# A change to a kernel

A Trainium2 kernel in Tile for eight cores. Each change is traced through the code before it is run; then its result is given, and at the end why.

## The inputs

From the reference program:

~~~python
kernel_name = 'mk_xattn_ffn_d1_seqx_r4_8b3185'
~~~

The reference program's inputs, by name, type and shape, before any split over the cores:

~~~text
x: bfloat16 [4, 512, 512]
ctx_512: bfloat16 [4, 512, 128]
L0_xattn_q_norm_w: bfloat16 [512]
L0_xattn_k_norm_w: bfloat16 [128]
L0_xattn_w_out: bfloat16 [512, 512]
L0_ffn_w_router: bfloat16 [512, 128]
L0_ffn_w_gate: bfloat16 [512, 2048]
L0_ffn_w_up: bfloat16 [512, 2048]
L0_ffn_w_down: bfloat16 [256, 512]
L0_ffn_amplitudes: bfloat16 [128, 8, 2]
L0_ffn_expert_scale: bfloat16 [128]
L0_ffn_shared_w_gate: bfloat16 [512, 512]
L0_ffn_shared_w_up: bfloat16 [512, 512]
L0_ffn_shared_w_down: bfloat16 [512, 512]
~~~

## The kernel

This version passes the check below.

~~~python
from contextlib import ExitStack
import ml_dtypes
import numpy as np
import concourse.bass as bass
from concourse import mybir
from concourse.libnrt import PhysicalAddress, logical_to_physical_core_id
from concourse.replica_groups import get_dma_mask_from_physical
BF = mybir.dt.bfloat16
F32 = mybir.dt.float32
ALU = mybir.AluOpType
ACT = mybir.ActivationFunctionType
P = 128
GROUP = [list(range(8))]
E = mybir.EngineType
BOUND2 = 75.0**2
ARRIVAL = (0, 2, 1, 3)
def input_shard_spec():
    return {
        "x": (("core_a", "core_b"), None, None),
        "ctx_512": (("core_a", "core_b"), None, None),
    }
def _tables():
    inv = 1.0 / 10000.0 ** (np.arange(0, 32, 2, dtype=np.float32) / 32.0)
    f = np.outer(np.arange(512, dtype=np.float32), inv)
    cos = np.concatenate([np.cos(f), np.cos(f)], -1)
    sin = np.concatenate([-np.sin(f), np.sin(f)], -1)
    q = np.zeros((2, P, 257), np.float32)
    i = np.arange(64)
    for h in range(2):
        for j in range(2):
            t = 2 * (128 * j + np.arange(P)) + h
            q[h, :, j * 64 : j * 64 + 32] = cos[t]
            q[h, :, j * 64 + 32 : j * 64 + 64] = sin[t]
        q[h, :, 256] = 2 * np.arange(P) + h
        q[h, :, 128:192] = np.where(2 * i[None, :] + h >= np.arange(P)[:, None], 0.0, -1e30)
    k = np.zeros((P, 256 + 128), np.float32)
    for kt in range(4):
        t = 128 * kt + np.arange(P)
        k[:, kt * 64 : kt * 64 + 32] = cos[t]
        k[:, kt * 64 + 32 : kt * 64 + 64] = sin[t]
    k[:, 256:] = np.eye(P)
    return q.astype(ml_dtypes.bfloat16), k.astype(ml_dtypes.bfloat16)
def kernel(tc, ins, outs):
    nc = tc.nc
    V, S, G, T, SP = nc.vector, nc.scalar, nc.gpsimd, nc.tensor, nc.sync
    out = outs[0]
    qt_np, kt_np = _tables()
    qtab = nc.inline_tensor(qt_np, name="qtab")
    ktab = nc.inline_tensor(kt_np, name="ktab")
    itab = nc.inline_tensor(np.tile(np.arange(256, dtype=np.float32), (P, 1)).astype(ml_dtypes.bfloat16), name="itab")
    pid = SP.partition_id()
    par = pid & 1
    with (
        tc.tile_pool(name="const", bufs=1) as cst,
        tc.tile_pool(name="w", bufs=1) as wp,
        tc.tile_pool(name="work", bufs=2) as wk,
        tc.tile_pool(name="ps", bufs=2, space=bass.MemoryType.PSUM) as pp,
    ):
        ctx = cst.tile([P, 4, P], BF, name="ctx")
        S.dma_start(out=ctx[:], in_=ins["ctx_512"][0].rearrange("(k p) c -> p k c", p=P))
        wkn = cst.tile([P, P], BF, name="wkn")
        S.dma_start(out=wkn[:], in_=ins["L0_xattn_k_norm_w"][:].unsqueeze(0).to_broadcast([P, P]))
        kc = cst.tile([P, 384], BF, name="kc")
        S.dma_start(out=kc[:], in_=ktab[:, :])
        wq = cst.tile([P, 512], BF, name="wq")
        S.dma_start(out=wq[:], in_=ins["L0_xattn_q_norm_w"][:].unsqueeze(0).to_broadcast([P, 512]))
        x = cst.tile([P, 2, 512], BF, name="x")
        xv = ins["x"][0].rearrange("(j p two) c -> two p j c", two=2, p=P)
        for j in range(2):
            SP.dma_start(out=x[:, j], in_=xv[bass.ds(par, 1)].squeeze(0)[:, j])
        qc = cst.tile([P, 257], BF, name="qc")
        SP.dma_start(out=qc[:], in_=qtab[bass.ds(par, 1)].squeeze(0))
        wr = wp.tile([P, 4, P], BF, name="wr")
        SP.dma_start(out=wr[:], in_=ins["L0_ffn_w_router"].rearrange("(a p) c -> p a c", p=P))
        wo = wp.tile([P, 4, 512], BF, name="wo")
        SP.dma_start(out=wo[:], in_=ins["L0_xattn_w_out"].rearrange("(a p) c -> p a c", p=P))
        amp = cst.tile([P, 16], BF, name="amp")
        G.dma_start(out=amp[:], in_=ins["L0_ffn_amplitudes"].rearrange("e k t -> e (k t)"))
        esc = cst.tile([P, 1], BF, name="esc")
        G.dma_start(out=esc[:], in_=ins["L0_ffn_expert_scale"][:].unsqueeze(1))
        def wload(name, lo, hi, tname):
            t = wp.tile([P, 4, hi - lo], BF, name=tname)
            SP.dma_start(out=t[:], in_=ins[name].rearrange("(a p) c -> p a c", p=P)[:, :, lo:hi])
            return t
        sg = wload("L0_ffn_shared_w_gate", 0, 512, "sg")
        su = wload("L0_ffn_shared_w_up", 0, 512, "su")
        wg, wu = [], []
        for f in range(4):
            wg.append(wload("L0_ffn_w_gate", f * 512, f * 512 + 512, f"wg{f}"))
            wu.append(wload("L0_ffn_w_up", f * 512, f * 512 + 512, f"wu{f}"))
        sd = wp.tile([P, 4, 512], BF, name="sd")
        SP.dma_start(out=sd[:], in_=ins["L0_ffn_shared_w_down"].rearrange("(a p) c -> p a c", p=P))
        wd = wp.tile([P, 2, 512], BF, name="wd")
        SP.dma_start(out=wd[:], in_=ins["L0_ffn_w_down"].rearrange("(a p) c -> p a c", p=P))
        iot = cst.tile([P, 256], BF, name="iot")
        SP.dma_start(out=iot[:], in_=itab[:, :])
        ident = kc[:, 256:384]
        nhalf = cst.tile([P, 4], F32, name="nhalf")
        V.memset(nhalf[:], -0.5)
        va = cst.tile([P, 4, 4, 33], BF, name="va")
        V.memset(va[:, :, :, 32:33], 1.0)
        warm = cst.tile([P, 512], BF, name="warm")
        V.memset(warm[:], 0.0)
        ph = [cst.tile([P, 2, 4, P], BF, name=f"ph{i}") for i in range(2)]
        for t in ph:
            V.memset(t[:], 0.0)
        kss = cst.tile([P, 4], F32, name="kss")
        junk = wk.tile([P, 512], BF, name="junk")
        rk = cst.tile([P, 4], F32, name="rk")
        kw = wk.tile([P, 4, 4, 32], BF, name="kw")
        kr = cst.tile([P, 4, P], BF, name="kr")
        kT = cst.tile([P, 512], BF, name="kT")
        kcos = kc[:, 0:256].rearrange("p (k s d) -> p k s d", k=4, s=2)
        kn2 = cst.tile([P, 4], F32, name="kn2")
        junk2 = wk.tile([P, 512], BF, name="junk2")
        def rope(src, dst, cos, sin, tag, eng=V):
            a, b = src.shape[1], src.shape[2]
            t1 = wk.tile([P, a, b, 32], BF, name=f"r1{tag}")
            t2 = wk.tile([P, a, b, 32], BF, name=f"r2{tag}")
            V.tensor_tensor(t1[:], src[:], cos.unsqueeze(2).to_broadcast([P, a, b, 32]), ALU.mult)
            yield
            eng.tensor_tensor(t2[:, :, :, 0:16], src[:, :, :, 16:32], sin[:, :, 0:16].unsqueeze(2).to_broadcast([P, a, b, 16]), ALU.mult)
            eng.tensor_tensor(t2[:, :, :, 16:32], src[:, :, :, 0:16], sin[:, :, 16:32].unsqueeze(2).to_broadcast([P, a, b, 16]), ALU.mult)
            yield
            if a == 1:
                t1v, t2v = (t[:].rearrange("p a (g n) d -> p (a g) n d", g=4) for t in (t1, t2))
            else:
                t1v, t2v = t1[:], t2[:]
            V.tensor_tensor(dst, t1v, t2v, ALU.add)
        def key_rope():
            V.tensor_tensor(kw[:].rearrange("p a b c -> p a (b c)"), ctx[:], wkn[:].unsqueeze(1).to_broadcast([P, 4, P]), ALU.mult)
            for kt in range(4):
                S.activation(junk[:, kt * P : kt * P + P], ctx[:, kt, :], ACT.Square, scale=P**-0.5, accum_out=kss[:, kt : kt + 1])
            ropes = rope(kw, kr[:].rearrange("p a (b c) -> p a b c", b=4), kcos[:, :, 0, :], kcos[:, :, 1, :], "k", G)
            next(ropes)
            next(ropes)
            for kt in range(4):
                S.activation(junk2[:, 0:P], kw[:, kt].rearrange("p b c -> p (b c)"), ACT.Square, accum_out=kn2[:, kt : kt + 1])
            yield
            for _ in ropes:
                pass
            kps = pp.tile([P, 512], BF, name="kps", tag="f", bufs=4)
            for kt in range(4):
                T.transpose(kps[:, kt * P : kt * P + P], kr[:, kt, :], ident)
            S.copy(kT[:], kps[:])
            yield
        def key_scale():
            V.tensor_scalar(kss[:], kss[:], 1e-5, 32.0, ALU.add, ALU.mult)
            G.tensor_tensor(rk[:], kss[:], nhalf[:], ALU.pow)
        qT = [cst.tile([P, 4, P], BF, name=f"qT{j}") for j in range(2)]
        def query(j):
            st = wk.tile([P, 6], F32, name="st")
            mv = wk.tile([P, 2], F32, name="mv")
            V.bn_stats(st[:], x[:, j, :])
            V.bn_aggr(mv[:], st[:])
            rq = wk.tile([P, 1], F32, name="rq")
            vv = wk.tile([P, 1], F32, name="vv")
            V.tensor_scalar(vv[:], mv[:, 1:2], 1.0 + 1e-5, 1e-10, ALU.mult, ALU.add)
            G.tensor_tensor(rq[:], vv[:], nhalf[:, 0:1], ALU.pow)
            yield
            qw = wk.tile([P, 1, 16, 32], BF, name="qw")
            V.scalar_tensor_tensor(qw[:].rearrange("p a b c -> p (a b c)"), x[:, j, :], mv[:, 0:1], wq[:], ALU.subtract, ALU.mult)
            qr = wk.tile([P, 4, 4, 32], BF, name="qr")
            qtb = qc[:, j * 64 : j * 64 + 64].rearrange("p (a s d) -> p a s d", a=1, s=2)
            ropes = rope(qw, qr[:].rearrange("p n g d -> p g n d"), qtb[:, :, 0, :], qtb[:, :, 1, :], "q")
            next(ropes)
            next(ropes)
            dg = wk.tile([P, P], BF, name="dg")
            V.tensor_scalar(dg[:], ident, rq[:], None, ALU.mult)
            for _ in ropes:
                pass
            yield
            qps = pp.tile([P, 512], F32, name="qps", tag="f", bufs=4)
            for n in range(4):
                T.matmul(qps[:, n * P : n * P + P], lhsT=qr[:, n].rearrange("p g d -> p (g d)"), rhs=dg[:], start=True, stop=True)
            yield
            (S.copy if j == 0 else V.tensor_copy)(qT[j][:].rearrange("p a b -> p (a b)"), qps[:])
            yield
        def gram(j):
            for n in range(4):
                T.matmul(gps_[:, j, :], lhsT=qT[j][:, n, :], rhs=qT[j][:, n, :], start=(n == 0), stop=(n == 3))
        mask = qc[:, 128:256]
        def fill(n):
            wps = pp.tile([P, 512], F32, name="wps", tag="f", bufs=4)
            for _ in range(n):
                T.matmul(wps[:], lhsT=warm[:, 0:P], rhs=warm[:], start=True, stop=True)
        def causal(j, kt, filler=True):
            sp = sps.tile([P, 2, 512], F32, name="sp", tag="s")
            w = 64 if kt == 2 * j + 1 else 128
            if kt >= 2 * j:
                for gi in range(2):
                    T.matmul(sp[:, gi, 0 : 4 * w], lhsT=ident, rhs=mask[:, 0:w].unsqueeze(1).to_broadcast([P, 4, w]), start=True, stop=False)
            elif filler:
                T.matmul(sp[:, 0, :], lhsT=warm[:, 0:P], rhs=warm[:], start=True, stop=True)
            return sp
        def products(j, kt, gp, sp=None, filler=True):
            w = 64 if kt == 2 * j + 1 else 128
            sp = sp or causal(j, kt, filler)
            for gi in range(2):
                g = 2 * gp + gi
                r = slice(32 * g, 32 * g + 32)
                T.matmul(
                    sp[:, gi, 0 : 4 * w],
                    lhsT=kT[r, kt * P : kt * P + P],
                    rhs=qT[j][r, :, P - w : P],
                    start=kt < 2 * j,
                    stop=True,
                )
            return sp
        def exps(j, kt, gp, sp):
            half = kt == 2 * j + 1
            w = 64 if half else 128
            pt = ph[gp] if half else wk.tile([P, 2, 4, P], BF, name="pt", bufs=4)
            S.activation(
                pt[:, :, :, P - w : P],
                sp[:, :, 0 : 4 * w].rearrange("p a (n q) -> p a n q", n=4),
                ACT.Exp,
                scale=rk[:, kt : kt + 1],
            )
            return pt
        def scores(j, kt, gp, sp=None, filler=True):
            return exps(j, kt, gp, products(j, kt, gp, sp, filler))
        def av_tiles():
            return [pp.tile([P, 8, 33], F32, name="av", tag="f", bufs=4) for _ in range(2)]
        def values(j, kt, gp, pt, av):
            for gi in range(2):
                for n in range(4):
                    T.matmul(
                        av[gp][:, gi * 4 + n, :],
                        lhsT=pt[:, gi, n, :],
                        rhs=va[:, kt, 2 * gp + gi, :],
                        start=(kt == 0 and gi == 0 and n == 0),
                        stop=(kt == 2 * j + 1 and gi == 1 and n == 3),
                        skip_group_check=True,
                    )
        def normalised(gp, av, ao):
            rec = wk.tile([P, 8], F32, name="rec")
            V.reciprocal(rec[:], av[gp][:, :, 32])
            V.tensor_tensor(
                ao[:, gp * 256 : gp * 256 + 256].rearrange("p (h d) -> p h d", h=8),
                av[gp][:, :, 0:32],
                rec[:].unsqueeze(2).to_broadcast([P, 8, 32]),
                ALU.mult,
            )
        def transposed(src, nblk, name, eng=None):
            tp = pp.tile([P, 512], BF, name="tp", tag="f", bufs=4)
            for b in range(nblk):
                T.transpose(tp[:, b * P : b * P + P], src[:, b * P : b * P + P], ident)
            dst = wk.tile([P, nblk, P], BF, name=name)
            (eng or S.copy)(dst[:].rearrange("p a b -> p (a b)"), tp[:, 0 : nblk * P])
            return dst
        def w_out_transposed(dst, cts=range(4)):
            for c in cts[::2]:
                wps = pp.tile([P, 2, 512], BF, name="wps", tag="f", bufs=4)
                for i in range(2):
                    for a in range(4):
                        T.transpose(wps[:, i, a * P : a * P + P], wo[:, a, (c + i) * P : (c + i) * P + P], ident)
                yield
                V.tensor_copy(dst[:, c : c + 2, :], wps[:])
        woT = wp.tile([P, 4, 512], BF, name="woT")
        def careful_attention():
            krs = wk.tile([P, 4, P], BF, name="krs", bufs=1)
            V.tensor_tensor(krs[:], kr[:], rk[:].unsqueeze(2).to_broadcast([P, 4, P]), ALU.mult)
            ksT = wk.tile([P, 512], BF, name="ksT", bufs=1)
            kp = pp.tile([P, 512], BF, name="kp", tag="f", bufs=4)
            for kt in range(4):
                T.transpose(kp[:, kt * P : kt * P + P], krs[:, kt, :], ident)
            S.copy(ksT[:], kp[:])
            tq = wk.tile([P, 1], F32, name="tq", bufs=1)
            V.tensor_copy(tq[:], qc[:, 256:257])
            pen = wk.tile([P, 256], F32, name="pen", bufs=1)
            V.tensor_scalar(pen[:], iot[:], tq[:], -1e30, ALU.is_gt, ALU.mult)
            aos = cst.tile([P, 2, 512], BF, name="aos")
            woS = wk.tile([P, 4, 512], BF, name="woS", bufs=1)
            for _ in w_out_transposed(woS):
                pass
            with tc.For_i(0, 4, 1, hint_engines=()) as n:
                for j in range(2):
                    L = 256 * j + 256
                    qn = wk.tile([P, P], BF, name="qn")
                    V.tensor_copy(qn[:], qT[j][:, bass.ds(n, 1), :].rearrange("p a q -> p (a q)"))
                    for g in range(4):
                        r = slice(32 * g, 32 * g + 32)
                        sp = pp.tile([P, 512], F32, name="ssp", tag="f", bufs=4)
                        T.matmul(sp[:, 0:L], lhsT=qn[r, :], rhs=ksT[r, 0:L], start=True, stop=True)
                        V.tensor_tensor(sp[:, L - 256 : L], sp[:, L - 256 : L], pen[:], ALU.add)
                        nm = wk.tile([P, 1], F32, name="snm")
                        V.tensor_reduce(nm[:], sp[:, 0:L], mybir.AxisListType.X, ALU.max, negate=True)
                        pr = wk.tile([P, 512], BF, name="spr")
                        dn = wk.tile([P, 1], F32, name="sdn")
                        S.activation(pr[:, 0:L], sp[:, 0:L], ACT.Exp, bias=nm[:], accum_out=dn[:])
                        V.reciprocal(dn[:], dn[:])
                        pT = transposed(pr, L // P, "spT")
                        op = pp.tile([P, 32], F32, name="sop", tag="f", bufs=4)
                        for kt in range(L // P):
                            T.matmul(op[:], lhsT=pT[:, kt, :], rhs=ctx[:, kt, g * 32 : g * 32 + 32], start=(kt == 0), stop=(kt == L // P - 1))
                        V.tensor_scalar(aos[:, j, bass.ds(n * 32 + g * 128, 32)], op[:], dn[:], None, ALU.mult)
            for j in range(2):
                aT = transposed(aos[:, j], 4, "aT")
                yp = pp.tile([P, 512], F32, name="syp", tag="f", bufs=4)
                for ct in range(4):
                    T.matmul(yp[:], lhsT=aT[:, ct, :], rhs=woS[:, ct, :], start=(ct == 0), stop=(ct == 3))
                V.tensor_tensor(x[:, j, :], yp[:], x[:, j, :], ALU.add)
                V.memset(qT[j][:], 0.0)
            V.memset(va[:, :, :, 0:32], 0.0)
            V.memset(ao0[:], 0.0)
            for t in pts:
                V.memset(t[:], 1.0)
            V.memset(s20[:], 0.0)
        def outproj_in(ao, eng):
            return transposed(ao, 4, "aT", eng)
        def residual(j):
            yp = pp.tile([P, 512], F32, name="yp", tag="f", bufs=4)
            T.matmul(yp[:], lhsT=ident, rhs=x[:, j, :], start=True, stop=False)
            return yp
        def outproj(yp, aT):
            for ct in range(4):
                T.matmul(yp[:], lhsT=aT[:, ct, :], rhs=woT[:, ct, :], start=False, stop=(ct == 3))
            st = wk.tile([P, 6], F32, name="st")
            mv = wk.tile([P, 2], F32, name="mv")
            V.bn_stats(st[:], yp[:])
            V.bn_aggr(mv[:], st[:])
            vv = wk.tile([P, 1], F32, name="vv")
            rs = wk.tile([P, 1], F32, name="rs")
            V.tensor_scalar(vv[:], mv[:, 1:2], 1e-5, None, ALU.add)
            G.tensor_tensor(rs[:], vv[:], nhalf[:, 0:1], ALU.pow)
            return yp, mv, rs
        def normed(yp, mv, rs):
            xn = wk.tile([P, 512], BF, name="xn2")
            V.tensor_scalar(xn[:], yp[:], mv[:, 0:1], rs[:], ALU.subtract, ALU.mult)
            return xn
        def mm4(ps, xT, w, c=slice(0, 512)):
            for ct in range(4):
                T.matmul(ps, lhsT=xT[:, ct, :], rhs=w[:, ct, c], start=(ct == 0), stop=(ct == 3))
        def router_logits(xT, exp=True):
            lp = pp.tile([P, P], F32, name="lp", tag="f", bufs=4)
            mm4(lp[:], xT, wr, slice(0, P))
            t8 = wk.tile([P, 8], F32, name="t8")
            V.max(t8[:], lp[:])
            nm = wk.tile([P, 1], F32, name="nm")
            V.tensor_scalar(nm[:], t8[:, 0:1], -1.0, None, ALU.mult)
            ee = wk.tile([P, P], F32, name="ee")
            zz = wk.tile([P, 1], F32, name="zz")
            if exp:
                S.activation(ee[:], lp[:], ACT.Exp, bias=nm[:], accum_out=zz[:])
            else:
                V.tensor_scalar(nm[:], nm[:], 0.5, None, ALU.mult)
                th = wk.tile([P, P], F32, name="th")
                S.activation(th[:], lp[:], ACT.Tanh, bias=nm[:], scale=0.5)
                dn = wk.tile([P, P], F32, name="dn")
                V.tensor_scalar(dn[:], th[:], -1.0, 1.0, ALU.mult, ALU.add)
                V.reciprocal(dn[:], dn[:])
                V.scalar_tensor_tensor(ee[:], th[:], 1.0, dn[:], ALU.add, ALU.mult, accum_out=zz[:])
            return lp, t8, ee, zz
        def router_top(lp, t8, ee, zz):
            em = wk.tile([P, P], BF, name="em")
            s4 = wk.tile([P, 1], F32, name="s4")
            V.scalar_tensor_tensor(em[:], lp[:], t8[:, 3:4], ee[:], ALU.is_ge, ALU.mult, accum_out=s4[:])
            V.scalar_tensor_tensor(zz[:], zz[:], 1e-8, s4[:], ALU.mult, ALU.add)
            V.reciprocal(zz[:], zz[:])
            return em, zz
        def router_mix(em, zz):
            emT = transposed(em, 1, "emT")
            cp = pp.tile([P, 8], F32, name="cp", tag="f", bufs=4)
            T.matmul(cp[:], lhsT=emT[:, 0, :], rhs=mix[:], start=True, stop=True)
            cc = wk.tile([P, 8], F32, name="cc")
            V.tensor_scalar(cc[:], cp[:], zz[:], None, ALU.mult)
            return cc
        class Ffn:
            def __init__(self, yp, xT):
                self.yp, self.xT, self.acc = yp, xT, None
            def gate(self, w):
                g = gps.tile([P, 512], F32, name="g", tag="g")
                mm4(g[:], self.xT, w)
                self.sl = wk.tile([P, 512], BF, name="sl")
                S.activation(self.sl[:], g[:], ACT.Silu)
            def shared_up(self):
                u = gps.tile([P, 512], F32, name="u", tag="g")
                mm4(u[:], self.xT, su)
                self.sh = wk.tile([P, 512], BF, name="sh")
                V.tensor_tensor(self.sh[:], u[:], self.sl[:], ALU.mult)
            def up(self, f, split=False):
                u = gps.tile([P, 512], F32, name="u", tag="g")
                us = [u, u]
                if split:
                    us[1] = gps.tile([P, 512], F32, name="u", tag="g")
                else:
                    mm4(u[:], self.xT, wu[f])
                pr = wk.tile([P, 512], BF, name="pr", bufs=3)
                for kk in range(2):
                    c = slice(kk * 256, kk * 256 + 256)
                    if split:
                        mm4(us[kk][:, c], self.xT, wu[f], c)
                    V.scalar_tensor_tensor(pr[:, c], us[kk][:, c], self.cc[:, 2 * f + kk : 2 * f + kk + 1], self.sl[:, c], ALU.mult, ALU.mult)
                if f in (0, 3):
                    self.acc, self.prev = pr, self.acc
                else:
                    na = wk.tile([P, 512], BF, name="acc")
                    V.tensor_tensor(na[:], self.acc[:], pr[:], ALU.add)
                    self.acc = na
            def shared_in(self):
                self.shT = transposed(self.sh, 4, "shT")
            def shared_down(self):
                for b in range(4):
                    T.matmul(self.yp[:], lhsT=self.shT[:, b, :], rhs=sd[:, b, :], start=False, stop=False, skip_group_check=True)
            def mix_in(self, src, first, last):
                if first:
                    self.mp = pp.tile([P, 2, P], F32, name="mp", tag="f", bufs=4)
                for kk in range(2):
                    for b in range(2):
                        o = kk * 256 + b * P
                        T.matmul(self.mp[:, b, :], lhsT=src[:, o : o + P], rhs=ident, start=(first and kk == 0 and b == 0), stop=(last and kk == 1 and b == 1), skip_group_check=True)
            def down(self):
                mxT = wk.tile([P, 2, P], BF, name="mxT")
                S.copy(mxT[:], self.mp[:])
                for b in range(2):
                    T.matmul(self.yp[:], lhsT=mxT[:, b, :], rhs=wd[:, b, :], start=False, stop=(b == 1), skip_group_check=True)
            def result(self):
                y = [wk.tile([P, 256], BF, name=f"y{i}") for i in range(2)]
                V.tensor_copy(y[0][:], self.yp[:, 0:256])
                S.copy(y[1][:], self.yp[:, 256:512])
                return y
        ov = out.rearrange("b (j p t) c -> j p b t c", j=2, t=2)
        every = [[cst.tile([P, 2, 512], BF, name=f"every{j}{b}") for b in range(4)] for j in range(2)]
        def route(src, dst):
            ps, pd = (logical_to_physical_core_id(c, 0) for c in (src, dst))
            pa = PhysicalAddress.from_phys(pd)
            return pa.pnc, pa.rid, get_dma_mask_from_physical(ps, pd)
        def gather(ys):
            slots = [t for e in every for t in e]
            with tc.collective(replica_groups=GROUP, shared_outs=[t[:] for t in slots], sems=8) as cc:
                for j, y in enumerate(ys):
                    for arm in tc.SwitchCoreId([E.Pool], n=128):
                        me, base = arm.logical, arm.logical - arm.logical % 8
                        if me == base:
                            if j == 0:
                                cc.wait_entry_barrier(synchronizes=[t[:] for t in slots])
                            for b in ARRIVAL:
                                total = sum(2 * route(base + r, base)[2].bit_count() for r in (2 * b, 2 * b + 1) if r)
                                cc.wait_inc(cc.sems[4 * j + b], total, acquire=[every[j][b][:]])
                        else:
                            tid, rid, mask = route(me, base)
                            b, h = divmod(me - base, 2)
                            for i in range(2):
                                cc.remote_dma(
                                    every[j][b][:, h, i * 256 : i * 256 + 256],
                                    y[i][:],
                                    remote_sem=cc.sems[4 * j + b],
                                    pid=tid,
                                    routing_id=rid,
                                    dma_engine_mask=mask,
                                )
                    with tc.If(pid == 0):
                        for i in range(2):
                            SP.dma_start(out=ov[j, :, 0, 0, i * 256 : i * 256 + 256], in_=y[i][:])
                        SP.dma_start(out=ov[j, :, 0, 1], in_=every[j][0][:, 1])
                        for b in ARRIVAL[1:]:
                            SP.dma_start(out=ov[j, :, b], in_=every[j][b][:])
        pools = ExitStack()
        sps = pools.enter_context(tc.tile_pool(name="sps", bufs=2, space=bass.MemoryType.PSUM))
        with tc.manual_schedule(engines={E.PE, E.Activation, E.DVE}):
            fill(11)
            ks, q0, q1 = key_rope(), query(0), query(1)
            next(ks)
            next(q0)
            key_scale()
            next(ks)
            G.tensor_copy(va[:, :, :, 0:32], ctx[:].rearrange("p k (g d) -> p k g d", g=4))
            sp = [causal(0, 0) for gp in range(2)]
            fill(3)
            next(q0)
            next(q0)
            w0, w2 = w_out_transposed(woT, (0, 1)), w_out_transposed(woT, (2, 3))
            next(w0)
            next(q0)
            next(q1)
            p00 = [scores(0, 0, gp, sp[gp]) for gp in range(2)]
            gps_ = pp.tile([P, 2, P], F32, name="gram", tag="f", bufs=4)
            gram(0)
            fill(1)
            av0 = av_tiles()
            p01 = [scores(0, 1, 0)]
            values(0, 0, 0, p00[0], av0)
            next(q1)
            for _ in w0:
                pass
            next(q1)
            p01.append(scores(0, 1, 1))
            values(0, 0, 1, p00[1], av0)
            next(q1)
            rk2 = cst.tile([P, 4], F32, name="rk2")
            V.tensor_tensor(rk2[:], rk[:], rk[:], ALU.mult)
            V.tensor_tensor(rk2[:], rk2[:], kn2[:], ALU.mult)
            mx2 = cst.tile([P, 2], BF, name="mx2")
            V.tensor_reduce(mx2[:, 1:2], rk2[:], mybir.AxisListType.X, ALU.max)
            q10 = scores(1, 0, 0)
            gram(1)
            V.tensor_reduce(mx2[:, 0:1], gps_[:].rearrange("p a b -> p (a b)"), mybir.AxisListType.X, ALU.max)
            values(0, 1, 0, p01[0], av0)
            bps = pp.tile([1, 2, P], F32, name="bps", tag="f", bufs=4)
            for i in range(2):
                T.matmul(bps[:, i, :], lhsT=mx2[:, i : i + 1], rhs=ident, start=True, stop=True)
            values(0, 1, 1, p01[1], av0)
            q11 = scores(1, 0, 1)
            ao0 = cst.tile([P, 512], BF, name="ao0")
            ao1 = cst.tile([P, 512], BF, name="ao1")
            bmx = cst.tile([1, 2], F32, name="bmx")
            V.tensor_reduce(bmx[:], bps[:], mybir.AxisListType.X, ALU.max)
            safe = cst.tile([1, 1], mybir.dt.int32, name="safe")
            V.tensor_scalar(safe[:], bmx[:, 0:1], bmx[:, 1:2], BOUND2, ALU.mult, ALU.is_le)
            normalised(0, av0, ao0)
            normalised(1, av0, ao0)
            next(w2)
            s20 = products(1, 1, 0)
            pts = [q10, q11]
            for _ in w2:
                pass
            ok = nc.values_load(safe[0:1, 0:1], min_val=0, max_val=1)
            with tc.If(ok == 0, preferred_fallthrough_block=False):
                careful_attention()
            q20 = exps(1, 1, 0, s20)
            aT0 = transposed(ao0, 4, "aT", V.tensor_copy)
            s21 = products(1, 1, 1, filler=False)
            q21 = exps(1, 1, 1, s21)
            yp0 = residual(0)
            av1 = av_tiles()
            values(1, 0, 0, q10, av1)
            values(1, 0, 1, q11, av1)
            a2 = cst.tile([P, 16], F32, name="a2")
            G.tensor_tensor(a2[:], amp[:], amp[:], ALU.mult)
            pk = cst.tile([P, 8], F32, name="pk")
            a2v = a2[:].rearrange("p (k t) -> p k t", t=2)
            V.tensor_tensor(pk[:], a2v[:, :, 0], a2v[:, :, 1], ALU.add)
            psum_ = cst.tile([P, 1], F32, name="psum_")
            V.tensor_reduce(psum_[:], pk[:], mybir.AxisListType.X, ALU.add)
            V.tensor_scalar(psum_[:], psum_[:], 1e-8, None, ALU.add)
            V.reciprocal(psum_[:], psum_[:])
            escf = cst.tile([P, 1], F32, name="escf")
            V.tensor_copy(escf[:], esc[:])
            mix = cst.tile([P, 8], BF, name="mix")
            V.tensor_scalar(mix[:], pk[:], psum_[:], escf[:], ALU.mult, ALU.mult)
            n0 = outproj(yp0, aT0)
            q30 = scores(1, 2, 0)
            values(1, 1, 0, q20, av1)
            q31 = scores(1, 2, 1)
            values(1, 1, 1, q21, av1)
            xn0 = normed(*n0)
            q40 = scores(1, 3, 0)
            values(1, 2, 0, q30, av1)
            xT0 = transposed(xn0, 4, "xT", V.tensor_copy)
            q41 = scores(1, 3, 1)
            pools.close()
            gps = pools.enter_context(tc.tile_pool(name="gps", bufs=4, space=bass.MemoryType.PSUM))
            values(1, 2, 1, q31, av1)
            r0 = router_logits(xT0)
            values(1, 3, 0, q40, av1)
            normalised(0, av1, ao1)
            e0 = router_top(*r0)
            f0 = Ffn(yp0, xT0)
            f0.gate(sg)
            values(1, 3, 1, q41, av1)
            normalised(1, av1, ao1)
            f0.shared_up()
            yp1 = residual(1)
            f0.gate(wg[0])
            f0.cc = router_mix(*e0)
            f0.up(0)
            aT1 = transposed(ao1, 4, "aT")
            f0.gate(wg[1])
            n1 = outproj(yp1, aT1)
            f0.up(1)
            f0.shared_in()
            f0.gate(wg[2])
            xn1 = normed(*n1)
            f0.up(2)
            f0.shared_down()
            xT1 = transposed(xn1, 4, "xT")
            f0.gate(wg[3])
            r1 = router_logits(xT1, exp=False)
            f0.up(3)
            e1 = router_top(*r1)
            f1 = Ffn(yp1, xT1)
            f1.gate(sg)
            f0.mix_in(f0.prev, True, False)
            f1.shared_up()
            f1.cc = router_mix(*e1)
            f0.mix_in(f0.acc, False, True)
            f1.gate(wg[0])
            f0.down()
            f1.up(0)
            y0 = f0.result()
            f1.gate(wg[1])
            f1.shared_in()
            f1.up(1)
            f1.shared_down()
            f1.gate(wg[2])
            f1.up(2)
            f1.gate(wg[3])
            f1.up(3, split=True)
            f1.mix_in(f1.prev, True, False)
            f1.mix_in(f1.acc, False, True)
            f1.down()
            y1 = f1.result()
        gather([y0, y1])
        pools.close()
~~~

## The check

Each version is built for the chip and then run in the instruction-level simulator with its race detector on. The run must end, and the outputs must be finite and agree with the reference within bounds. A version can fail by a data race, a semaphore race, a deadlock, NaN or inf, wrong values, a read of memory that it has not written, or a refusal by the build. The simulator fills memory that was never written with NaN and refuses most reads of bytes that still belong to an earlier tile. Tile gives a tile its slot at its first write; tiles of one tag take their slots in the order in which the code first writes them, while other ready work may be reordered; a deadlock over slots is found when the kernel is built.

## Change 1, to the kernel above

~~~diff
--- before.py
+++ after.py
@@ -24,7 +24,7 @@
     f = np.outer(np.arange(512, dtype=np.float32), inv)
     cos = np.concatenate([np.cos(f), np.cos(f)], -1)
     sin = np.concatenate([-np.sin(f), np.sin(f)], -1)
-    q = np.zeros((2, P, 257), np.float32)
+    q = np.zeros((2, P, 321), np.float32)
     i = np.arange(64)
     for h in range(2):
         for j in range(2):
@@ -32,6 +32,7 @@
             q[h, :, j * 64 : j * 64 + 32] = cos[t]
             q[h, :, j * 64 + 32 : j * 64 + 64] = sin[t]
         q[h, :, 256] = 2 * np.arange(P) + h
+        q[h, :, 257:321] = 2 * i[None, :] + h >= np.arange(P)[:, None]
         q[h, :, 128:192] = np.where(2 * i[None, :] + h >= np.arange(P)[:, None], 0.0, -1e30)
     k = np.zeros((P, 256 + 128), np.float32)
     for kt in range(4):
@@ -68,7 +69,7 @@
         xv = ins["x"][0].rearrange("(j p two) c -> two p j c", two=2, p=P)
         for j in range(2):
             SP.dma_start(out=x[:, j], in_=xv[bass.ds(par, 1)].squeeze(0)[:, j])
-        qc = cst.tile([P, 257], BF, name="qc")
+        qc = cst.tile([P, 321], BF, name="qc")
         SP.dma_start(out=qc[:], in_=qtab[bass.ds(par, 1)].squeeze(0))
         wr = wp.tile([P, 4, P], BF, name="wr")
         SP.dma_start(out=wr[:], in_=ins["L0_ffn_w_router"].rearrange("(a p) c -> p a c", p=P))
@@ -101,9 +102,9 @@
         V.memset(va[:, :, :, 32:33], 1.0)
         warm = cst.tile([P, 512], BF, name="warm")
         V.memset(warm[:], 0.0)
-        ph = [cst.tile([P, 2, 4, P], BF, name=f"ph{i}") for i in range(2)]
-        for t in ph:
-            V.memset(t[:], 0.0)
+        ph = cst.tile([P, 2, 2, 4, P], BF, name="ph")
+        phv = ph[:].rearrange("p a b n q -> p (a b n) q")
+        V.memset(phv[:, :, 0:64], 0.0)
         kss = cst.tile([P, 4], F32, name="kss")
         junk = wk.tile([P, 512], BF, name="junk")
         rk = cst.tile([P, 4], F32, name="rk")
@@ -160,6 +161,7 @@
             yield
             qw = wk.tile([P, 1, 16, 32], BF, name="qw")
             V.scalar_tensor_tensor(qw[:].rearrange("p a b c -> p (a b c)"), x[:, j, :], mv[:, 0:1], wq[:], ALU.subtract, ALU.mult)
+            yield
             qr = wk.tile([P, 4, 4, 32], BF, name="qr")
             qtb = qc[:, j * 64 : j * 64 + 64].rearrange("p (a s d) -> p a s d", a=1, s=2)
             ropes = rope(qw, qr[:].rearrange("p n g d -> p g n d"), qtb[:, :, 0, :], qtb[:, :, 1, :], "q")
@@ -178,59 +180,63 @@
             yield
         def gram(j):
             for n in range(4):
-                T.matmul(gps_[:, j, :], lhsT=qT[j][:, n, :], rhs=qT[j][:, n, :], start=(n == 0), stop=(n == 3))
+                T.matmul(gram_ps[:, j, :], lhsT=qT[j][:, n, :], rhs=qT[j][:, n, :], start=(n == 0), stop=(n == 3))
         mask = qc[:, 128:256]
         def fill(n):
             wps = pp.tile([P, 512], F32, name="wps", tag="f", bufs=4)
             for _ in range(n):
                 T.matmul(wps[:], lhsT=warm[:, 0:P], rhs=warm[:], start=True, stop=True)
-        def causal(j, kt, filler=True):
+        def causal():
             sp = sps.tile([P, 2, 512], F32, name="sp", tag="s")
-            w = 64 if kt == 2 * j + 1 else 128
-            if kt >= 2 * j:
+            for gi in range(2):
+                T.matmul(sp[:, gi, :], lhsT=ident, rhs=mask.unsqueeze(1).to_broadcast([P, 4, P]), start=True, stop=False)
+            return sp
+        def products(j, kt, gp, sp=None):
+            first = sp is None
+            if first:
+                sp = sps.tile([P, 2, 512], F32, name="sp", tag="s")
+            for gi in range(2):
+                r = slice(64 * gp + 32 * gi, 64 * gp + 32 * gi + 32)
+                T.matmul(sp[:, gi, :], lhsT=kT[r, kt * P : kt * P + P], rhs=qT[j][r, :, :], start=first, stop=True)
+            return sp
+        def half_products(j, hide):
+            kt = 2 * j + 1
+            sp = sps.tile([P, 2, 512], F32, name="sp", tag="s")
+            if hide:
                 for gi in range(2):
-                    T.matmul(sp[:, gi, 0 : 4 * w], lhsT=ident, rhs=mask[:, 0:w].unsqueeze(1).to_broadcast([P, 4, w]), start=True, stop=False)
-            elif filler:
-                T.matmul(sp[:, 0, :], lhsT=warm[:, 0:P], rhs=warm[:], start=True, stop=True)
-            return sp
-        def products(j, kt, gp, sp=None, filler=True):
-            w = 64 if kt == 2 * j + 1 else 128
-            sp = sp or causal(j, kt, filler)
-            for gi in range(2):
-                g = 2 * gp + gi
+                    T.matmul(sp[:, gi, :], lhsT=ident, rhs=mask[:, 0:64].unsqueeze(1).to_broadcast([P, 8, 64]), start=True, stop=False, skip_group_check=True)
+            for g in (0, 1, 2, 3):
+                gp, gi = divmod(g, 2)
                 r = slice(32 * g, 32 * g + 32)
                 T.matmul(
-                    sp[:, gi, 0 : 4 * w],
+                    sp[:, gi, gp * 256 : gp * 256 + 256],
                     lhsT=kT[r, kt * P : kt * P + P],
-                    rhs=qT[j][r, :, P - w : P],
-                    start=kt < 2 * j,
+                    rhs=qT[j][r, :, 64:P],
+                    start=not hide,
                     stop=True,
+                    skip_group_check=True,
                 )
             return sp
-        def exps(j, kt, gp, sp):
-            half = kt == 2 * j + 1
-            w = 64 if half else 128
-            pt = ph[gp] if half else wk.tile([P, 2, 4, P], BF, name="pt", bufs=4)
-            S.activation(
-                pt[:, :, :, P - w : P],
-                sp[:, :, 0 : 4 * w].rearrange("p a (n q) -> p a n q", n=4),
-                ACT.Exp,
-                scale=rk[:, kt : kt + 1],
-            )
+        def exps(kt, sp):
+            pt = wk.tile([P, 2, 4, P], BF, name="pt", bufs=6)
+            S.activation(pt[:].rearrange("p a n q -> p (a n q)"), sp[:].rearrange("p a c -> p (a c)"), ACT.Exp, scale=rk[:, kt : kt + 1])
             return pt
-        def scores(j, kt, gp, sp=None, filler=True):
-            return exps(j, kt, gp, products(j, kt, gp, sp, filler))
+        def half_exps(j, sp):
+            S.activation(phv[:, :, 64:P], sp[:].rearrange("p a (m q) -> p (a m) q", q=64), ACT.Exp, scale=rk[:, 2 * j + 1 : 2 * j + 2])
+        def hide(pv):
+            V.tensor_tensor(pv, pv, qc[:, 257:321].unsqueeze(1).to_broadcast([P, pv.shape[1], 64]), ALU.mult)
         def av_tiles():
             return [pp.tile([P, 8, 33], F32, name="av", tag="f", bufs=4) for _ in range(2)]
         def values(j, kt, gp, pt, av):
+            half = kt == 2 * j + 1
             for gi in range(2):
                 for n in range(4):
                     T.matmul(
                         av[gp][:, gi * 4 + n, :],
-                        lhsT=pt[:, gi, n, :],
+                        lhsT=ph[:, gi, gp, n, :] if half else pt[:, gi, n, :],
                         rhs=va[:, kt, 2 * gp + gi, :],
                         start=(kt == 0 and gi == 0 and n == 0),
-                        stop=(kt == 2 * j + 1 and gi == 1 and n == 3),
+                        stop=(half and gi == 1 and n == 3),
                         skip_group_check=True,
                     )
         def normalised(gp, av, ao):
@@ -274,6 +280,8 @@
             woS = wk.tile([P, 4, 512], BF, name="woS", bufs=1)
             for _ in w_out_transposed(woS):
                 pass
+            bank = pp.tile([P, 512], F32, name="bank", tag="f", bufs=4)
+            tp, op = bank[:].bitcast(BF), bank[:, 256:288]
             with tc.For_i(0, 4, 1, hint_engines=()) as n:
                 for j in range(2):
                     L = 256 * j + 256
@@ -281,20 +289,21 @@
                     V.tensor_copy(qn[:], qT[j][:, bass.ds(n, 1), :].rearrange("p a q -> p (a q)"))
                     for g in range(4):
                         r = slice(32 * g, 32 * g + 32)
-                        sp = pp.tile([P, 512], F32, name="ssp", tag="f", bufs=4)
-                        T.matmul(sp[:, 0:L], lhsT=qn[r, :], rhs=ksT[r, 0:L], start=True, stop=True)
-                        V.tensor_tensor(sp[:, L - 256 : L], sp[:, L - 256 : L], pen[:], ALU.add)
+                        T.matmul(bank[:, 0:L], lhsT=qn[r, :], rhs=ksT[r, 0:L], start=True, stop=True)
+                        V.tensor_tensor(bank[:, L - 256 : L], bank[:, L - 256 : L], pen[:], ALU.add)
                         nm = wk.tile([P, 1], F32, name="snm")
-                        V.tensor_reduce(nm[:], sp[:, 0:L], mybir.AxisListType.X, ALU.max, negate=True)
+                        V.tensor_reduce(nm[:], bank[:, 0:L], mybir.AxisListType.X, ALU.max, negate=True)
                         pr = wk.tile([P, 512], BF, name="spr")
                         dn = wk.tile([P, 1], F32, name="sdn")
-                        S.activation(pr[:, 0:L], sp[:, 0:L], ACT.Exp, bias=nm[:], accum_out=dn[:])
+                        S.activation(pr[:, 0:L], bank[:, 0:L], ACT.Exp, bias=nm[:], accum_out=dn[:])
                         V.reciprocal(dn[:], dn[:])
-                        pT = transposed(pr, L // P, "spT")
-                        op = pp.tile([P, 32], F32, name="sop", tag="f", bufs=4)
+                        pT = wk.tile([P, 4, P], BF, name="spT")
                         for kt in range(L // P):
-                            T.matmul(op[:], lhsT=pT[:, kt, :], rhs=ctx[:, kt, g * 32 : g * 32 + 32], start=(kt == 0), stop=(kt == L // P - 1))
-                        V.tensor_scalar(aos[:, j, bass.ds(n * 32 + g * 128, 32)], op[:], dn[:], None, ALU.mult)
+                            T.transpose(tp[:, kt * P : kt * P + P], pr[:, kt * P : kt * P + P], ident)
+                        S.copy(pT[:, 0 : L // P, :].rearrange("p a b -> p (a b)"), tp[:, 0:L])
+                        for kt in range(L // P):
+                            T.matmul(op, lhsT=pT[:, kt, :], rhs=ctx[:, kt, g * 32 : g * 32 + 32], start=(kt == 0), stop=(kt == L // P - 1))
+                        V.tensor_scalar(aos[:, j, bass.ds(n * 32 + g * 128, 32)], op, dn[:], None, ALU.mult)
             for j in range(2):
                 aT = transposed(aos[:, j], 4, "aT")
                 yp = pp.tile([P, 512], F32, name="syp", tag="f", bufs=4)
@@ -302,13 +311,15 @@
                     T.matmul(yp[:], lhsT=aT[:, ct, :], rhs=woS[:, ct, :], start=(ct == 0), stop=(ct == 3))
                 V.tensor_tensor(x[:, j, :], yp[:], x[:, j, :], ALU.add)
                 V.memset(qT[j][:], 0.0)
+            V.tensor_copy(yp0[:], x[:, 0, :])
+            stats(yp0, st0)
             V.memset(va[:, :, :, 0:32], 0.0)
-            V.memset(ao0[:], 0.0)
+            for t in av1:
+                V.memset(t[:], 0.0)
             for t in pts:
                 V.memset(t[:], 1.0)
-            V.memset(s20[:], 0.0)
-        def outproj_in(ao, eng):
-            return transposed(ao, 4, "aT", eng)
+            for t in sp1:
+                V.memset(t[:], 0.0)
         def residual(j):
             yp = pp.tile([P, 512], F32, name="yp", tag="f", bufs=4)
             T.matmul(yp[:], lhsT=ident, rhs=x[:, j, :], start=True, stop=False)
@@ -316,16 +327,16 @@
         def outproj(yp, aT):
             for ct in range(4):
                 T.matmul(yp[:], lhsT=aT[:, ct, :], rhs=woT[:, ct, :], start=False, stop=(ct == 3))
-            st = wk.tile([P, 6], F32, name="st")
-            mv = wk.tile([P, 2], F32, name="mv")
+        def stat_tiles():
+            return [wk.tile([P, n], F32, name=f"ln{n}{i}") for i, n in enumerate((6, 2, 1, 1))]
+        def stats(yp, tiles):
+            st, mv, vv, rs = tiles
             V.bn_stats(st[:], yp[:])
             V.bn_aggr(mv[:], st[:])
-            vv = wk.tile([P, 1], F32, name="vv")
-            rs = wk.tile([P, 1], F32, name="rs")
             V.tensor_scalar(vv[:], mv[:, 1:2], 1e-5, None, ALU.add)
             G.tensor_tensor(rs[:], vv[:], nhalf[:, 0:1], ALU.pow)
-            return yp, mv, rs
-        def normed(yp, mv, rs):
+        def normed(yp, tiles):
+            _, mv, _, rs = tiles
             xn = wk.tile([P, 512], BF, name="xn2")
             V.tensor_scalar(xn[:], yp[:], mv[:, 0:1], rs[:], ALU.subtract, ALU.mult)
             return xn
@@ -464,68 +475,83 @@
             next(ks)
             next(q0)
             key_scale()
+            next(q0)
             next(ks)
             G.tensor_copy(va[:, :, :, 0:32], ctx[:].rearrange("p k (g d) -> p k g d", g=4))
-            sp = [causal(0, 0) for gp in range(2)]
-            fill(3)
+            sp = [causal() for gp in range(2)]
+            fill(2)
             next(q0)
             next(q0)
             w0, w2 = w_out_transposed(woT, (0, 1)), w_out_transposed(woT, (2, 3))
             next(w0)
             next(q0)
             next(q1)
-            p00 = [scores(0, 0, gp, sp[gp]) for gp in range(2)]
-            gps_ = pp.tile([P, 2, P], F32, name="gram", tag="f", bufs=4)
+            next(q1)
+            next(q1)
+            p00 = [exps(0, products(0, 0, gp, sp[gp])) for gp in range(2)]
+            gram_ps = pp.tile([P, 2, P], F32, name="gram", tag="f", bufs=4)
             gram(0)
-            fill(1)
-            av0 = av_tiles()
-            p01 = [scores(0, 1, 0)]
-            values(0, 0, 0, p00[0], av0)
+            fill(2)
+            half_exps(0, half_products(0, True))
             next(q1)
             for _ in w0:
                 pass
             next(q1)
-            p01.append(scores(0, 1, 1))
-            values(0, 0, 1, p00[1], av0)
-            next(q1)
+            av0 = av_tiles()
+            for gp in range(2):
+                values(0, 0, gp, p00[gp], av0)
+            q10 = exps(0, products(1, 0, 0))
+            gram(1)
+            next(w2)
             rk2 = cst.tile([P, 4], F32, name="rk2")
             V.tensor_tensor(rk2[:], rk[:], rk[:], ALU.mult)
             V.tensor_tensor(rk2[:], rk2[:], kn2[:], ALU.mult)
             mx2 = cst.tile([P, 2], BF, name="mx2")
             V.tensor_reduce(mx2[:, 1:2], rk2[:], mybir.AxisListType.X, ALU.max)
-            q10 = scores(1, 0, 0)
-            gram(1)
-            V.tensor_reduce(mx2[:, 0:1], gps_[:].rearrange("p a b -> p (a b)"), mybir.AxisListType.X, ALU.max)
-            values(0, 1, 0, p01[0], av0)
+            V.tensor_reduce(mx2[:, 0:1], gram_ps[:].rearrange("p a b -> p (a b)"), mybir.AxisListType.X, ALU.max)
+            for gp in range(2):
+                values(0, 1, gp, None, av0)
+            q11 = exps(0, products(1, 0, 1))
+            ao0 = cst.tile([P, 512], BF, name="ao0")
+            ao1 = cst.tile([P, 512], BF, name="ao1")
+            normalised(0, av0, ao0)
+            normalised(1, av0, ao0)
+            for _ in w2:
+                pass
             bps = pp.tile([1, 2, P], F32, name="bps", tag="f", bufs=4)
             for i in range(2):
                 T.matmul(bps[:, i, :], lhsT=mx2[:, i : i + 1], rhs=ident, start=True, stop=True)
-            values(0, 1, 1, p01[1], av0)
-            q11 = scores(1, 0, 1)
-            ao0 = cst.tile([P, 512], BF, name="ao0")
-            ao1 = cst.tile([P, 512], BF, name="ao1")
+            fill(1)
+            aT0 = transposed(ao0, 4, "aT", V.tensor_copy)
+            q20 = exps(1, products(1, 1, 0))
             bmx = cst.tile([1, 2], F32, name="bmx")
             V.tensor_reduce(bmx[:], bps[:], mybir.AxisListType.X, ALU.max)
             safe = cst.tile([1, 1], mybir.dt.int32, name="safe")
             V.tensor_scalar(safe[:], bmx[:, 0:1], bmx[:, 1:2], BOUND2, ALU.mult, ALU.is_le)
-            normalised(0, av0, ao0)
-            normalised(1, av0, ao0)
-            next(w2)
-            s20 = products(1, 1, 0)
-            pts = [q10, q11]
-            for _ in w2:
-                pass
+            yp0 = residual(0)
+            outproj(yp0, aT0)
+            q21 = exps(1, products(1, 1, 1))
+            av1 = av_tiles()
+            values(1, 0, 0, q10, av1)
+            values(1, 0, 1, q11, av1)
+            st0 = stat_tiles()
+            stats(yp0, st0)
+            q30 = exps(2, products(1, 2, 0))
+            s31 = products(1, 2, 1)
+            pts = [q20, q21, q30]
+            sp1 = [s31]
             ok = nc.values_load(safe[0:1, 0:1], min_val=0, max_val=1)
             with tc.If(ok == 0, preferred_fallthrough_block=False):
                 careful_attention()
-            q20 = exps(1, 1, 0, s20)
-            aT0 = transposed(ao0, 4, "aT", V.tensor_copy)
-            s21 = products(1, 1, 1, filler=False)
-            q21 = exps(1, 1, 1, s21)
-            yp0 = residual(0)
-            av1 = av_tiles()
-            values(1, 0, 0, q10, av1)
-            values(1, 0, 1, q11, av1)
+            q31 = exps(2, s31)
+            values(1, 1, 0, q20, av1)
+            values(1, 1, 1, q21, av1)
+            xn0 = normed(yp0, st0)
+            hide(q30[:].rearrange("p a n q -> p (a n) q")[:, :, 0:64])
+            half_exps(1, half_products(1, False))
+            xT0 = transposed(xn0, 4, "xT", V.tensor_copy)
+            values(1, 2, 0, q30, av1)
+            hide(q31[:].rearrange("p a n q -> p (a n) q")[:, :, 0:64])
             a2 = cst.tile([P, 16], F32, name="a2")
             G.tensor_tensor(a2[:], amp[:], amp[:], ALU.mult)
             pk = cst.tile([P, 8], F32, name="pk")
@@ -539,26 +565,17 @@
             V.tensor_copy(escf[:], esc[:])
             mix = cst.tile([P, 8], BF, name="mix")
             V.tensor_scalar(mix[:], pk[:], psum_[:], escf[:], ALU.mult, ALU.mult)
-            n0 = outproj(yp0, aT0)
-            q30 = scores(1, 2, 0)
-            values(1, 1, 0, q20, av1)
-            q31 = scores(1, 2, 1)
-            values(1, 1, 1, q21, av1)
-            xn0 = normed(*n0)
-            q40 = scores(1, 3, 0)
-            values(1, 2, 0, q30, av1)
-            xT0 = transposed(xn0, 4, "xT", V.tensor_copy)
-            q41 = scores(1, 3, 1)
+            r0 = router_logits(xT0)
+            hide(phv[:, :, 64:P])
             pools.close()
             gps = pools.enter_context(tc.tile_pool(name="gps", bufs=4, space=bass.MemoryType.PSUM))
             values(1, 2, 1, q31, av1)
-            r0 = router_logits(xT0)
-            values(1, 3, 0, q40, av1)
+            f0 = Ffn(yp0, xT0)
+            f0.gate(sg)
+            values(1, 3, 0, None, av1)
             normalised(0, av1, ao1)
             e0 = router_top(*r0)
-            f0 = Ffn(yp0, xT0)
-            f0.gate(sg)
-            values(1, 3, 1, q41, av1)
+            values(1, 3, 1, None, av1)
             normalised(1, av1, ao1)
             f0.shared_up()
             yp1 = residual(1)
@@ -567,11 +584,13 @@
             f0.up(0)
             aT1 = transposed(ao1, 4, "aT")
             f0.gate(wg[1])
-            n1 = outproj(yp1, aT1)
+            outproj(yp1, aT1)
+            st1 = stat_tiles()
+            stats(yp1, st1)
             f0.up(1)
             f0.shared_in()
             f0.gate(wg[2])
-            xn1 = normed(*n1)
+            xn1 = normed(yp1, st1)
             f0.up(2)
             f0.shared_down()
             xT1 = transposed(xn1, 4, "xT")
~~~

### Trace

1. Hunks in order.
- `q` and `qc` widen from 257 to 321 columns. Columns 257:321 hold a 0/1 visibility mask.
- `ph` becomes one tile `[P, 2, 2, 4, P]` with the view `phv`. Only its columns 0:64 are cleared.
- `query` gains a yield after `qw`, and `gps_` is renamed `gram_ps`.
- `causal` and `products` are rewritten. `half_products`, `half_exps` and `hide` are new. The `pt` tag goes from 4 to 6 buffers.
- `values` reads `ph[:, gi, gp, n, :]` for half tiles.
- `careful_attention` uses one `bank` tile of tag `f` for scores, transposes and output. It also repairs `yp0`, `st0`, `av1`, `pts` and `sp1`.
- `stat_tiles` and `stats` split the layer-norm statistics from `outproj`.
- The main schedule is reordered, with the `If` later, and `normed` takes the tiles.

2. Do the generators still stop where the schedule expects? `query` now yields after `rq`, `qw`, `dg`, the `qps` matmuls and the copy. For q0 the calls are: one before `key_scale()`, one after it, two after `fill(2)`, and one after `next(w0)`. The fifth does the copy, before `products(0, 0, ...)`. For q1 there are three calls, then one after `half_exps(0, ...)` and one after w0. The fifth writes `qT[1]` before `products(1, 0, 0)` and `gram(1)`. The counts agree.

3. Are all bytes of `ph` written before `values` reads them? Columns 0:64 come from `V.memset(phv[:, :, 0:64], 0.0)`, and 64:128 from `half_exps`. In `phv` the middle index is gi*8 + gp*4 + n. In the PSUM view `"p a (m q) -> p (a m) q"` it is gi*8 + m, with m = gp*4 + n from column gp*256 + n*64. The two agree, and so does `ph[:, gi, gp, n, :]`.

4. Is the masking right? Query p has offset 2p+h within its 256 tokens. For kt = 2j, queries 64 and up see all keys, and the first 64 need the triangle. For kt = 2j+1, queries 0:64 see none and the rest need the same triangle.
- j=0, kt=0 uses `causal()`. j=0, kt=1 adds `mask[:, 0:64]` eight times.
- j=1, kt=2 is multiplied on q30 and q31 before `values(1, 2, ...)`. kt=3 is multiplied through `hide(phv[:, :, 64:P])` before `values(1, 3, ...)`.

Unmasked exponents in the safe branch stay within the norm bound of 75, about 3.7e32, finite in bf16; times 0 gives 0. The parameter named `hide` in `half_products` shadows the function only locally. The bf16 operand at column 257 starts at byte 514, a multiple of its element size.

5. Do the `f` slots run out? There are four.
- Before av0: the w0 tile, gram and qps1, at most three besides a passing fill.
- At `next(w2)`: gram, two av0 tiles and the w2 tile, four. `bps` comes after the gram reduction and the w2 copy, so it finds a slot.
- At av1: `bps`, `tp` and `yp0` precede. The `tp` copy and the `bmx` reduction come earlier in DVE order, so two slots come free.
- In the `If`: yp0 and two av1 tiles are held and one slot remains. `kp`, two `wps`, `bank`, then `tp` and `syp` in turn use it one at a time.
- After it: `tp` for xT0, then `lp`, four in all. `yp1` follows `router_top` and `normalised`.

No cycle appears. The `sps` tiles number two, and `half_products(1, False)` reuses the one that q30's exp released. With six `pt` buffers, p00 is read well before q31 is written.

6. Does the unsafe branch leave sound state? `av1` is cleared to 0 with its written-bits set by `values(1, 0, ...)`, `pts` become 1, and `s31` and `qT` become 0. The ones column of `va` survives, so the denominators are positive and ao1 is 0. `yp0` is rewritten from x and `stats` is repeated. In the loop, `bank` is reused by row tiles g = 0..3, but a DVE or ACT read of the bank and the writes that depend on it stand between one score matmul and the next. That orders those row tiles.

7. Which row tiles write which PSUM bank? `products` uses
`r = slice(64 * gp + 32 * gi, 64 * gp + 32 * gi + 32)` into `sp[:, gi, :]`. One call writes bank 0 from one row tile and bank 1 from another, so each bank has one row tile.

`half_products` differs: `for g in (0, 1, 2, 3)`, `gp, gi = divmod(g, 2)`, output `sp[:, gi, gp * 256 : gp * 256 + 256]`, operands `kT[r, ...]` and `qT[j][r, :, 64:P]` with r starting at 32g.
- g=0: rows 0:32, bank 0, columns 0:256.
- g=1: rows 32:64, bank 1, columns 0:256.
- g=2: rows 64:96, bank 0, columns 256:512.
- g=3: rows 96:128, bank 1, columns 256:512.

So bank 0 is written by row tiles 0 and 64, and bank 1 by 32 and 96. All four cover 128 output partitions, hence every quadrant.

8. Does anything order g=0 and g=2? Only g=1 lies between them, on row group 32 and the other bank. The Trainium skill's TensorE page has matmuls on distinct row groups run concurrently, starting about 4 ns apart. A 256-column stream lasts over 100 ns, so g=2 starts while g=0 is still writing.

Disjoint columns do not help. The PSUM page says different row tiles may not access one bank at the same time, that software must order them, and that two such writes in one bank × quadrant raise a collision at four or more columns. Completion in program order does not stop the overlap.

Could Tile insert an order? Two TensorE instructions of one tile get queue order only, which does not suffice across row tiles. The code adds no semaphore or dependency, and `skip_group_check=True` concerns accumulation groups only. With `hide` true, the K=128 mask matmuls occupy all row groups and precede the four; they do not separate g=0 from g=2. The second call, for j=1, has the same pattern with `start=True`.

9. Do the accumulation bits themselves hold? With the mask, `start=True` over 512 columns sets every bit and the four then add. Without it, g=2's start clears the bits of bank 0, but g=0 needs no further accumulation. Values would be right if the writes were serial.

10. Weighing: masks, layout, slots, generators and the fallback branch close. What remains is the unordered pair of row tiles in one bank, on every run, first at `half_exps(0, half_products(0, True))`. The forecast is a PSUM bank conflict reported as a race. The main doubt is whether the detector treats two TensorE writes to disjoint columns as a conflict.

Verdict before the run: it fails with a data race (chance of passing: 27 in 100).

### Result

The version failed with a data race.

~~~text
concourse.bass_interp.WorkerRaceCondition: Worker process crashed during simulation: 1 (exit code 1), 2 (exit code 1), 3 (exit code 1), 4 (exit code 1), 5 (exit code 1), 6 (exit code 1), 7 (exit code 1), 8 (exit code 1)
Worker 1 raised bass_rust.PsumBankConflict: PSUM bank conflict (core 0): PE WRITE(sp_301) and the earlier PE WRITE(sp_301) both use PSUM bank 4, partitions 0-31, and nothing orders them: the earlier instruction is PE instruction #92 and engine PE is only synchronized with PE instructions through #70. PSUM collision: two Tensor Engine matmuls from different row tiles (stationary operands at SBUF partitions 0 and 64, tiling mode 32x128) write the same PSUM bank quadrant (partitions 0-127 and 0-127) without ordering. The PE array runs different row tiles of one tiling mode concurrently; on trn2 t [cut]
Prior Instruction I-304 :  PE Matmult out=[dt.float32@sp_301_set:[[1024, 128], [1, 256]]] in=[dt.bfloat16@qT0_171_set+64:[[512, 32], [128, 4], [1, 64]], dt.bfloat16@kT_168_set+128:[[512, 32], [1, 128]]] start_tensor_calc=False stop_tensor_calc=True tile_size=(32, 128) tile_position=(0, 0) ldweights=False  layer=timed_kernel
Current Instruction I-306 :  PE Matmult out=[dt.float32@sp_301_set+256:[[1024, 128], [1, 256]]] in=[dt.bfloat16@qT0_171_set+32832:[[512, 32], [128, 4], [1, 64]], dt.bfloat16@kT_168_set+32896:[[512, 32], [1, 128]]] start_tensor_calc=False stop_tensor_calc=True tile_size=(32, 128) tile_position=(64, 0) ldweights=False  layer=timed_kernel
Prior Instruction Traceback:
File "kernel.py", line 495, in kernel
half_exps(0, half_products(0, True))
File "kernel.py", line 211, in half_products
T.matmul(
~~~

## Trying a fix

Steps 7 and 8 found this fault: I-304 is g=0 (tile_position 0, 0) and I-306 is g=2 (64, 0), both in bank 4 of sp_301. PE #92 lies beyond the synchronized #70. A repair must give every row tile its own bank; both calls share these lines.

~~~diff
--- before.py
+++ after.py
@@ -202,13 +202,13 @@
         def half_products(j, hide):
             kt = 2 * j + 1
-            sp = sps.tile([P, 2, 512], F32, name="sp", tag="s")
+            sp = [sps.tile([P, 2, 512], F32, name="sp", tag="s") for _ in range(2)]
             if hide:
-                for gi in range(2):
-                    T.matmul(sp[:, gi, :], lhsT=ident, rhs=mask[:, 0:64].unsqueeze(1).to_broadcast([P, 8, 64]), start=True, stop=False, skip_group_check=True)
+                for g in range(4):
+                    T.matmul(sp[g // 2][:, g % 2, 0:256], lhsT=ident, rhs=mask[:, 0:64].unsqueeze(1).to_broadcast([P, 4, 64]), start=True, stop=False, skip_group_check=True)
             for g in (0, 1, 2, 3):
                 gp, gi = divmod(g, 2)
                 r = slice(32 * g, 32 * g + 32)
                 T.matmul(
-                    sp[:, gi, gp * 256 : gp * 256 + 256],
+                    sp[gp][:, gi, 0:256],
                     lhsT=kT[r, kt * P : kt * P + P],
                     rhs=qT[j][r, :, 64:P],
@@ -223,5 +223,6 @@
             return pt
         def half_exps(j, sp):
-            S.activation(phv[:, :, 64:P], sp[:].rearrange("p a (m q) -> p (a m) q", q=64), ACT.Exp, scale=rk[:, 2 * j + 1 : 2 * j + 2])
+            for gp in range(2):
+                S.activation(ph[:, :, gp, :, 64:P], sp[gp][:, :, 0:256].rearrange("p a (n q) -> p a n q", n=4), ACT.Exp, scale=rk[:, 2 * j + 1 : 2 * j + 2])
         def hide(pv):
             V.tensor_tensor(pv, pv, qc[:, 257:321].unsqueeze(1).to_broadcast([P, pv.shape[1], 64]), ALU.mult)
~~~

The two tiles span four banks, so each of the four row tiles writes a bank of its own. The sps pool has exactly two slots; before either call the exponentials that release both slots are already issued, so no slot cycle should form. Each exponential reads only the written columns 0:256 and fills the same part of ph as before. The remaining risk is a later fault in the reordered schedule that this stop hid. Chance of passing: 86 in 100.

The patched version passed the check.

The run confirms the separation of row tiles in both calls; the patched version was not run on a chip. It cures the fault and adds no order between matmuls. It gives up the merged activation: each half step now needs two and takes both `sps` slots. "must give every row tile its own bank" is too strong: an order between g=0 and g=2, and between g=1 and g=3, would also do.

## Why change 1 failed

The deciding rule stands in the Trainium skill's PSUM page: different row tiles may not write one bank × quadrant at the same time, and software must order them. Before the change each `sp` tile served one `gp`, so each bank had a single row tile.

A chip would meet this fault too: the PSUM page measured error 1004 at four or more fp32 columns per matmul, and here there are 256.

The trace in hindsight. Steps 7 and 8 decided it, and they hold. The closing doubt, whether the detector counts two TensorE writes to disjoint columns as a conflict, is settled: for different row tiles it does. The failing run stopped in the first call; the second, `half_products(1, False)`, had the same pattern, and the patched version mends both, since they share the function. The slot counts of step 5 for the `f` tiles are untouched by the patch. Its remark that `half_products(1, False)` reuses one `sps` slot no longer describes the patched version, where that call takes both, after the exponentials of q30 and q31.

To carry over. When matmuls with K below 128 are packed into one PSUM tile, list for each bank the start partitions of the operands. Two different row tiles of one tiling mode in one bank × quadrant need an order between them, even at disjoint columns.
